# A change to a kernel

A Trainium2 kernel in Tile. Each change is traced through the code before it is run; then its result is given, and at the end why.

## The inputs

The reference program's inputs, by name, type and shape:

~~~text
x: float32 [128, 128, 2048]
itok_B_0_15: int32 [128]
itok_B_8_3872: int32 [128]
L0_cond_weights: float32 [16, 128, 128]
L1_cond_log_dt: float32 [128]
L1_cond_C: float32 [128, 64, 2]
L1_cond_log_A_real: float32 [128, 64]
L1_cond_A_imag: float32 [128, 64]
L1_cond_D: float32 [128]
~~~

## The kernel

This version passes the check below.

~~~python
import math
from contextlib import ExitStack, nullcontext
import concourse.bass as bass
import concourse.tile as tile
from concourse import mybir
from concourse.masks import make_identity
F32 = mybir.dt.float32
FR = mybir.dt.float32r
I32 = mybir.dt.int32
U8 = mybir.dt.uint8
AF = mybir.ActivationFunctionType
ALU = mybir.AluOpType
PSUM = bass.MemoryType.PSUM
DRAM = bass.MemoryType.DRAM
P = 128
NB = 128
T = 2048
SEGS = (4, 4)
NSEG = len(SEGS)
HG = 8
NPIECE = 16
NREP = 32
FILL = (4, 4)
PRIO = 200
PACE = 4
GEN1 = 5
PINS = "av"
SWAP = [k ^ 1 for k in range(32)]
NST = 64
SEG0 = [2 * P * sum(SEGS[:k]) for k in range(NSEG)]
MAGIC = 12582912.0
LOG2E = 1.4426950408889634
LN2_HI = 0.693359375
LN2_LO = -2.12194440e-4
def _inv2pi():
    v = 1.0 / (2.0 * math.pi)
    c1 = math.floor(v * 2**14) / 2**14
    c2 = math.floor((v - c1) * 2**26) / 2**26
    return c1, c2, v - c1 - c2
C1, C2, C3 = _inv2pi()
def _body(ctx, tc, x, cond, lens, w0, log_dt, cmat, log_ar, a_im, dvec, out):
    nc = tc.nc
    H = P
    const = ctx.enter_context(tc.tile_pool(name="const", bufs=1))
    dram = ctx.enter_context(tc.tile_pool(name="dram", bufs=1, space=DRAM))
    ps_y = ctx.enter_context(tc.tile_pool(name="ps_y", bufs=1, space=PSUM))
    ps_u = ctx.enter_context(tc.tile_pool(name="ps_u", bufs=2, space=PSUM))
    ps_a = ctx.enter_context(tc.tile_pool(name="ps_a", bufs=4, space=PSUM))
    xin_pool = ctx.enter_context(tc.tile_pool(name="xin", bufs=3))
    wb_pool = ctx.enter_context(tc.tile_pool(name="wb", bufs=4))
    xt_d = [dram.tile([H, P, n, P], F32, name=f"xt{s}") for s, n in enumerate(2 * m for m in SEGS)]
    kp_d = dram.tile([H, 383], F32, name="kp_d")
    rep_d = [dram.tile([NREP, HG, 383], F32, name=f"rep{g}") for g in range(H // HG)]
    tab_d = dram.tile([H // HG, P, 6, HG * 16], F32, name="tab_d")
    car_d = [dram.tile([H, P, NB], F32, name=f"car{s}") for s in range(NSEG - 1)]
    ident = const.tile([P, P], F32, name="ident")
    make_identity(nc, ident)
    lr = const.tile([P, H], F32, name="lr")
    li = const.tile([P, H], F32, name="li")
    mask = [const.tile([P, 2, m, NB], U8, name=f"mask{s}") for s, m in enumerate(SEGS)]
    gidx = const.tile([1, NB], I32, name="gidx")
    wsb = const.tile([P, 16, P], F32, name="wsb")
    def bcast(src, n):
        return bass.AP(tensor=src.tensor, offset=src.offset, ap=[[0, P], [1, n]])
    pinned = [False]
    picks = []
    def pin(ins):
        return tc.keep_in_program_order(ins) if pinned[0] else ins
    def dma(*args):
        return pin(nc.sync.dma_start(*args))
    def mm(*args, **kw):
        return pin(nc.tensor.matmul(*args, **kw))
    def tr(*args):
        return pin(nc.tensor.transpose(*args))
    def acopy(*args):
        return pina(nc.scalar.copy(*args))
    def vec(op, *args):
        return pinv(getattr(nc.vector, op)(*args))
    def pina(ins):
        return tc.keep_in_program_order(ins) if pinned[0] and "a" in PINS else ins
    def pinv(ins):
        return tc.keep_in_program_order(ins) if pinned[0] and "v" in PINS else ins
    class First:
        def __init__(self, s, pools):
            self.s, self.pools = s, pools
            self.nch = 2 * SEGS[s]
            self.bs = P // self.nch
            self.ng = NB // self.bs
            self.banks = self.nch // 4
            self.xb = 8 // self.nch
            self.n = NB * self.banks
            self.at = 0
            self.fetched = 0
            self.xi, self.wb = {}, {}
            self.stage = None
        def fetch(self):
            s, b0 = self.s, self.fetched * self.xb
            if b0 >= NB:
                return
            assert self.fetched <= (self.at // self.banks) // self.xb + 2
            self.fetched += 1
            ts = self.nch * P
            xi = xin_pool.tile([P, self.xb, ts], F32, tag="xi", name=f"xi{s}_{b0}")
            dma(xi, x[b0 : b0 + self.xb, :, SEG0[s] : SEG0[s] + ts].rearrange("b c t -> c b t"))
            for k in range(self.xb):
                b = b0 + k
                wb = wb_pool.tile([P, P], F32, tag="wb", name=f"wb{s}_{b}")
                with tc.issue_after(picks[-4].ins) if len(picks) >= 4 else nullcontext():
                    at = nc.gpsimd.value_load(gidx[0:1, b : b + 1], min_val=0, max_val=15 * P)
                    picks.append(
                        pin(nc.gpsimd.tensor_copy(wb, wsb.rearrange("p k d -> p (k d)")[:, bass.ds(at, P)]))
                    )
                self.xi[b], self.wb[b] = xi[:, k], wb
        def unit(self, ahead=2):
            b, half = divmod(self.at, self.banks)
            g, bi = divmod(b, self.bs)
            if bi == 0 and half == 0:
                self.stage = self.pools[g % len(self.pools)].tile([P, H, self.nch, self.bs], F32, tag="stage", name=f"stage{self.s}_{g}")
            while self.fetched <= b // self.xb + ahead and self.fetched * self.xb < NB:
                self.fetch()
            ps = ps_a.tile([P, 4, P], F32, tag="aux", name=f"l0_{self.s}_{b}_{half}")
            for k in range(4):
                c = half * 4 + k
                mm(ps[:, k, :], self.xi[b][:, c * P : (c + 1) * P], self.wb[b], start=True, stop=True)
            acopy(self.stage[:, :, half * 4 : half * 4 + 4, bi].rearrange("p d c -> p c d"), ps)
            self.at += 1
            if bi == self.bs - 1 and half == self.banks - 1:
                stores.extend((self.s, g, self.stage, k) for k in range(NPIECE))
    stores = []
    def store():
        if stores:
            s, g, stage, k = stores.pop(0)
            q = H // NPIECE
            hs = slice(k * q, (k + 1) * q)
            dma(
                xt_d[s][hs, :, g, :].rearrange("h t n -> t h n"),
                stage[:, hs].rearrange("p h c b -> p h (c b)"),
            )
    def prep(pool, tabp):
        v = nc.vector
        def small(name, w=NST, dt=F32, tag=None):
            return pool.tile([P, w], dt, tag=tag or name, name=name)
        nc.sync.dma_start(wsb, w0.rearrange("k c d -> c k d"))
        v.tensor_tensor(wsb, wsb, ident[:, None, :].to_broadcast([P, 16, P]), ALU.add)
        nc.sync.dma_start(gidx, cond.rearrange("(o b) -> o b", o=1))
        v.tensor_scalar(gidx, gidx, P, None, ALU.mult)
        yield
        lni = small("ci2", NB, I32)
        nc.sync.dma_start(lni, bcast(lens, NB))
        lnf = small("lnf", NB)
        v.tensor_copy(lnf, lni)
        ti = small("ti", T // P, I32)
        nc.gpsimd.iota(ti, [[P, T // P]], base=0, channel_multiplier=1)
        tf = small("tf", T // P)
        v.tensor_copy(tf, ti)
        for s in range(NSEG):
            for c in range(2 * SEGS[s]):
                k = SEG0[s] // P + c
                v.tensor_scalar(mask[s][:, c % 2, c // 2, :], lnf, tf[:, k : k + 1], None, ALU.is_gt)
        yield
        ldt = small("ldt", 1)
        nc.sync.dma_start(ldt, log_dt.rearrange("(h o) -> h o", o=1))
        cc = small("cc", 2 * NST)
        nc.sync.dma_start(cc, cmat.rearrange("h n r -> h (n r)"))
        la = small("la")
        nc.sync.dma_start(la, log_ar)
        ai = small("ai")
        nc.sync.dma_start(ai, a_im)
        def exp_parts(xv, w, tag):
            n, r, u = (pool.tile([P, 16 * NST], F32, tag="b4", bufs=6, name=f"e{k}_{tag}")[:, :w] for k in range(3))
            v.tensor_scalar(r, xv, -87.0, 88.0, ALU.max, ALU.min)
            v.tensor_scalar(n, r, LOG2E, MAGIC, ALU.mult, ALU.add)
            v.tensor_scalar(n, n, -MAGIC, None, ALU.add)
            v.scalar_tensor_tensor(r, n, -LN2_HI, r, ALU.mult, ALU.add)
            v.scalar_tensor_tensor(r, n, -LN2_LO, r, ALU.mult, ALU.add)
            v.tensor_scalar(u, r, 1.0 / 5040, None, ALU.mult)
            for k in (720, 120, 24, 6, 2):
                v.scalar_tensor_tensor(u, u, 1.0 / k, r, ALU.add, ALU.mult)
            v.scalar_tensor_tensor(r, u, 1.0, r, ALU.add, ALU.mult)
            sc = pool.tile([P, 16 * NST], I32, tag="b4", bufs=6, name=f"i_{tag}")
            v.tensor_scalar(sc[:, :w], n, 127.0, 8388608.0, ALU.add, ALU.mult)
            return r, sc[:, :w].bitcast(F32)
        def rnd(dst, src, grid=1.0):
            v.tensor_scalar(dst, src, MAGIC * grid, None, ALU.add)
            v.tensor_scalar(dst, dst, -MAGIC * grid, None, ALU.add)
        dt = small("dt", 1)
        p_, s_ = exp_parts(ldt, 1, "dt")
        v.scalar_tensor_tensor(dt, p_, 1.0, s_, ALU.add, ALU.mult)
        ea = small("ea")
        p_, s_ = exp_parts(la, NST, "la")
        v.scalar_tensor_tensor(ea, p_, 1.0, s_, ALU.add, ALU.mult)
        re = small("re")
        v.tensor_scalar(re, ea, dt[:, 0:1], -1.0, ALU.mult, ALU.mult)
        th = small("th")
        v.tensor_scalar(th, ai, dt[:, 0:1], None, ALU.mult)
        yield
        th1r = small("th1", NST, FR)
        v.tensor_copy(th1r, th)
        th1 = th1r.bitcast(F32)
        th2 = small("th2")
        v.tensor_sub(th2, th, th1)
        a0 = small("a0")
        a1 = small("a1")
        a2 = small("a2")
        fhi = small("fhi")
        flo = small("flo")
        v.tensor_scalar(a0, th1, C1, None, ALU.mult)
        rnd(a1, a0)
        v.tensor_sub(a0, a0, a1)
        v.tensor_scalar(a1, th2, C1, None, ALU.mult)
        v.scalar_tensor_tensor(a1, th1, C2, a1, ALU.mult, ALU.add)
        v.tensor_scalar(a2, th2, C2, None, ALU.mult)
        v.scalar_tensor_tensor(a2, th, C3, a2, ALU.mult, ALU.add)
        v.tensor_add(fhi, a0, a1)
        rnd(fhi, fhi, 2.0**-12)
        v.tensor_sub(a0, a0, fhi)
        v.tensor_add(a0, a0, a1)
        v.tensor_add(flo, a0, a2)
        yield
        NP9 = 9 * NST
        ang = pool.tile([P, 2, NP9], F32, tag="ang", name="ang")
        g = ang[:, 0, :]
        q = ang[:, 1, :]
        for k in range(9):
            v.tensor_scalar(g[:, k * NST : (k + 1) * NST], fhi, float(2**k), None, ALU.mult)
        rnd(q, g)
        v.tensor_sub(g, g, q)
        for k in range(9):
            gk = g[:, k * NST : (k + 1) * NST]
            v.scalar_tensor_tensor(gk, flo, float(2**k), gk, ALU.mult, ALU.add)
        rnd(q, g)
        v.tensor_sub(g, g, q)
        v.tensor_scalar(q, g, 0.25, None, ALU.add)
        tmp = pool.tile([P, 16 * NST], F32, tag="b4", bufs=6, name="tmp9")[:, :NP9]
        rnd(tmp, q)
        v.tensor_sub(q, q, tmp)
        v.tensor_scalar(ang, ang, 2.0 * math.pi, None, ALU.mult)
        v.tensor_scalar(ang, ang, -3.1415925, 3.1415925, ALU.max, ALU.min)
        yield
        sh = small("sh")
        nc.scalar.activation(sh, g[:, :NST], AF.Sin, scale=0.5)
        nc.scalar.activation(ang, ang, AF.Sin)
        sn, cs = g, q
        rem = pool.tile([P, 16 * NST], F32, tag="b4", bufs=6, name="rem")[:, :NP9]
        for k in range(9):
            v.tensor_scalar(rem[:, k * NST : (k + 1) * NST], re, float(2**k), None, ALU.mult)
        p_, s_ = exp_parts(rem, NP9, "mag")
        er = small("er")
        v.tensor_scalar(a0, s_[:, :NST], -1.0, None, ALU.add)
        v.tensor_mul(a1, p_[:, :NST], s_[:, :NST])
        v.tensor_add(a0, a0, a1)
        v.tensor_mul(a0, a0, cs[:, :NST])
        v.tensor_mul(a1, sh, sh)
        v.scalar_tensor_tensor(er, a1, -2.0, a0, ALU.mult, ALU.add)
        v.scalar_tensor_tensor(rem, p_, 1.0, s_, ALU.add, ALU.mult)
        v.tensor_mul(sn, sn, rem)
        v.tensor_mul(cs, cs, rem)
        yield
        def pw(k):
            return cs[:, k * NST : (k + 1) * NST], sn[:, k * NST : (k + 1) * NST]
        ccv = cc.rearrange("p (n r) -> p n r", r=2)
        c0, c1 = ccv[:, :, 0], ccv[:, :, 1]
        ei = pw(0)[1]
        nr, ni, csr, csi, cpr = (
            small(n, tag=t) for n, t in (("nr", "th"), ("ni", "th2"), ("csr", "flo"), ("csi", "la"), ("cpr", "re"))
        )
        cpi = small("cpi")
        v.tensor_mul(nr, c0, er)
        v.tensor_mul(a0, c1, ei)
        v.tensor_sub(nr, nr, a0)
        v.tensor_mul(ni, c0, ei)
        v.tensor_mul(a0, c1, er)
        v.tensor_add(ni, ni, a0)
        den = small("den", tag="fhi")
        v.tensor_mul(den, ea, ea)
        v.tensor_mul(a0, ai, ai)
        v.tensor_add(den, den, a0)
        v.tensor_mul(csr, ni, ai)
        v.tensor_mul(a0, nr, ea)
        v.tensor_sub(csr, csr, a0)
        v.tensor_mul(csi, ni, ea)
        v.tensor_mul(a0, nr, ai)
        v.tensor_add(csi, csi, a0)
        v.tensor_scalar(csi, csi, -1.0, None, ALU.mult)
        v.reciprocal(a1, den)
        v.tensor_mul(csr, csr, a1)
        v.tensor_mul(csi, csi, a1)
        yield
        def cmul(o_r, o_i, x_r, x_i, y_r, y_i, t):
            v.tensor_mul(o_r, x_r, y_r)
            v.tensor_mul(t, x_i, y_i)
            v.tensor_sub(o_r, o_r, t)
            v.tensor_mul(o_i, x_r, y_i)
            v.tensor_mul(t, x_i, y_r)
            v.tensor_add(o_i, o_i, t)
        l1r, l1i = pw(0)
        cmul(cpr, cpi, csr, csi, l1r, l1i, a0)
        gr, gi, hr, hi, zr, zi = (pool.tile([P, 16, NST], F32, tag="b4", bufs=6, name=f"pw{k}") for k in range(6))
        def scratch():
            return pool.tile([P, 8, NST], F32, tag="t2", name="ctmp")
        def cmul16(o, x, y):
            y = [a[:, None, :].to_broadcast([P, 8, NST]) for a in y]
            ctmp = scratch()
            for k in range(2):
                c = slice(8 * k, 8 * k + 8)
                cmul(o[0][:, c], o[1][:, c], x[0][:, c], x[1][:, c], *y, ctmp)
        def powers(o_r, o_i, k0):
            ctmp = scratch()
            v.memset(o_r[:, 0, :], 1.0)
            v.memset(o_i[:, 0, :], 0.0)
            b_r, b_i = pw(k0)
            v.tensor_copy(o_r[:, 1, :], b_r)
            v.tensor_copy(o_i[:, 1, :], b_i)
            for lev in range(1, 4):
                n = 2**lev
                b_r, b_i = (a[:, None, :].to_broadcast([P, n, NST]) for a in pw(k0 + lev))
                cmul(o_r[:, n : 2 * n, :], o_i[:, n : 2 * n, :], o_r[:, :n, :], o_i[:, :n, :],
                     b_r, b_i, ctmp[:, :n, :])
        powers(gr, gi, 0)
        yield
        powers(hr, hi, 4)
        yield
        def emit_table(idx, rows, name):
            tab = tabp.tile([P, H, 16], F32, tag="tab", name=f"tab_{name}")
            for qd in range(4):
                asm = pool.tile([P, 4, NST, 2], F32, tag="t2", name=f"asm_{name}_{qd}")
                for r, (src, f) in enumerate(rows):
                    v.tensor_scalar(asm[:, :, :, r], src[:, qd * 4 : qd * 4 + 4, :], f, None, ALU.mult)
                pt = ps_y.tile([P, 4, H], F32, tag=f"y{qd % 2}", name=f"pt_{name}_{qd}")
                for k in range(4):
                    nc.tensor.transpose(pt[:, k, :], asm[:, k].rearrange("p n r -> p (n r)"), ident)
                nc.scalar.copy(tab[:, :, qd * 4 : qd * 4 + 4].rearrange("p h k -> p k h"), pt)
                yield tab
            if idx is not None:
                nc.sync.dma_start(
                    tab_d[:, :, idx, :].rearrange("g p n -> p g n"),
                    tab.rearrange("p (g h) k -> p g (h k)", h=HG),
                )
        def run_table(holder, *args):
            for tab in emit_table(*args):
                holder[0] = tab
                yield
        hold = [None]
        yield from run_table(hold, 4, ((hr, 2.0), (hi, -2.0)), "a1c")
        a1c = hold[0]
        cmul16((zr, zi), (gr, gi), (csr, csi))
        yield
        yield from run_table(hold, None, ((zr, 1.0), (zi, 1.0)), "cg")
        cg = hold[0]
        zt = pool.tile([P, 127], F32, tag="zt", name="zt")
        v.memset(zt, 0.0)
        nc.sync.dma_start(kp_d[:, 0:127], zt)
        d1 = pool.tile([1, H], F32, tag="d1", name="d1")
        nc.sync.dma_start(d1, dvec.rearrange("(o h) -> o h", o=1))
        v.tensor_scalar(d1, d1, 1.0, None, ALU.add)
        for q4 in range(4):
            kp = ps_u.tile([16, 32, 16], F32, tag="u", name=f"kp{q4}")
            hq = slice(q4 * 32, q4 * 32 + 32)
            for k in range(32):
                h = q4 * 32 + k
                nc.tensor.matmul(kp[:, k, :], a1c[:, h, :], cg[:, h, :], start=True, stop=True)
            ksb = pool.tile([16, 32, 16], F32, tag="t2", name=f"ksb{q4}")
            nc.scalar.copy(ksb, kp)
            v.tensor_add(ksb[0:1, :, 0], ksb[0:1, :, 0], d1[:, hq])
            nc.sync.dma_start(kp_d[hq, 127:383].rearrange("h (i j) -> i h j", j=16), ksb)
            yield
        cmul16((zr, zi), (hr, hi), (cpr, cpi))
        yield
        yield from run_table(hold, 0, ((gr, 1.0), (gr, 1.0)), "gr")
        yield from run_table(hold, 1, ((gi, 1.0), (gi, 1.0)), "gi")
        yield from run_table(hold, 2, ((zr, 1.0), (zi, 1.0)), "a1b")
        yield from run_table(hold, 3, ((zi, -1.0), (zr, 1.0)), "a2b")
        yield from run_table(hold, 5, ((hi, -2.0), (hr, -2.0)), "a2c")
        asm = pool.tile([P, 4, NST, 2], F32, tag="t2", name="asm_l")
        b_r, b_i = pw(8)
        for r in range(2):
            v.tensor_copy(asm[:, 0, :, r], b_r)
            v.tensor_scalar(asm[:, 1, :, r], b_i, 2.0 * r - 1.0, None, ALU.mult)
        pt = ps_y.tile([P, 4, H], F32, tag="y0", name="pt_l")
        for k in range(2):
            nc.tensor.transpose(pt[:, k, :], asm[:, k].rearrange("p n r -> p (n r)"), ident)
        nc.scalar.copy(lr, pt[:, 0, :])
        nc.scalar.copy(li, pt[:, 1, :])
        yield
    stage_pool = ctx.enter_context(tc.tile_pool(name="stage", bufs=1))
    with ExitStack() as st:
        stage_pool0 = st.enter_context(tc.tile_pool(name="stage0", bufs=1))
        prep_pool = st.enter_context(tc.tile_pool(name="prep", bufs=1))
        tab_pool = st.enter_context(tc.tile_pool(name="tabp", bufs=2))
        gen = prep(prep_pool, tab_pool)
        next(gen)
        first = First(0, (stage_pool0, stage_pool))
        done = False
        for k in range(first.n):
            first.unit()
            store()
            if k % PACE == 0 and not done and next(gen, 0) == 0:
                done = True
        for _ in gen:
            pass
        for _ in range(2):
            store()
    with ExitStack() as st:
        xs_pool = st.enter_context(tc.tile_pool(name="xs", bufs=3))
        s_pool = st.enter_context(tc.tile_pool(name="st", bufs=2))
        xr_pool = st.enter_context(tc.tile_pool(name="xr", bufs=3))
        o_pool = st.enter_context(tc.tile_pool(name="o", bufs=2))
        w_pool = st.enter_context(tc.tile_pool(name="wts", bufs=2))
        g_pool = st.enter_context(tc.tile_pool(name="gen", bufs=1))
        units = [(s, h) for s in range(NSEG) for h in range(H)]
        U = {}
        def w_load(s, h0):
            if s == 0 and h0 % HG == 0:
                dma(
                    rep_d[h0 // HG],
                    bass.AP(tensor=kp_d[0:1, 0:1].tensor, offset=kp_d[h0 : h0 + 1, 0:1].offset,
                            ap=[[0, NREP], [383, HG], [1, 383]]),
                )
            if h0 % HG == 0:
                tabs = w_pool.tile([P, 6, HG, 16], F32, tag="tabs", name=f"tabs{s}_{h0}")
                dma(tabs.rearrange("p a h k -> p a (h k)"), tab_d[h0 // HG])
                U["tabs"] = tabs
            traw = g_pool.tile([P, 2, 256], F32, tag="traw", bufs=2, name=f"traw{s}_{h0}")
            for q in range(0, P, NREP):
                r0 = rep_d[h0 // HG][0:1, h0 % HG : h0 % HG + 1, 127 - q : 128 - q]
                dma(
                    traw[q : q + NREP],
                    bass.AP(tensor=r0.tensor, offset=r0.offset, ap=[[HG * 383 - 1, NREP], [383, 2], [1, 256]]),
                )
            U[(s, h0, "l")] = (U["tabs"], traw)
        def w_gen(s, h0):
            tabs, traw = U[(s, h0, "l")]
            k0 = h0 % HG
            tmp = g_pool.tile([P, 2, 16, 16], F32, tag="gtmp", name=f"gtmp{s}_{h0}")
            d3 = [P, 16, 16]
            made = []
            for a1, a2, rev, name in ((2, 3, True, "bt"), (4, 5, False, "cr")):
                o = g_pool.tile([P, 2, 16, 16], F32, tag=name, name=f"{name}{s}_{h0}")
                made.append(o)
                if name == "cr":
                    U[(s, h0, "g")] = (traw, *made)
                for k in range(2):
                    x1, x2, g1, g2 = (tabs[:, i, k0 + k, :] for i in (a1, a2, 0, 1))
                    if rev:
                        x1, x2, g1, g2 = (a[:, ::-1] for a in (x1, x2, g1, g2))
                    i1, i2 = (a[:, :, None].to_broadcast(d3) for a in (x1, x2))
                    j1, j2 = (a[:, None, :].to_broadcast(d3) for a in (g1, g2))
                    yield pin(nc.gpsimd.tensor_tensor(o[:, k], i1, j1, ALU.mult))
                    yield pin(nc.gpsimd.tensor_tensor(tmp[:, k], i2, j2, ALU.mult))
                yield pin(nc.gpsimd.tensor_tensor(o, o, tmp, ALU.add))
        gens = []
        def gen_some(k):
            while gens and k > 0:
                if next(gens[0], None) is None:
                    gens.pop(0)
                else:
                    k -= 1
        def w_parts(s, h0, name, shape, src):
            hi = w_pool.tile(shape, FR, tag=name + "h", name=f"{name}h{s}_{h0}")
            acopy(hi, src)
            lo = w_pool.tile(shape, FR, tag=name + "l", name=f"{name}l{s}_{h0}")
            for k in range(2):
                w = U.setdefault((s, h0 + k, "w"), {})
                w[name + "h"], w[name + "l"] = hi[:, k], lo[:, k]
            return lambda: vec("tensor_sub", lo, src, hi.bitcast(F32))
        def w_split_b(s, h0):
            bt = U[(s, h0, "g")][1]
            pb = ps_a.tile([P, 2, 2, P], F32, tag="aux", name=f"pb{s}_{h0}")
            for k in range(2):
                for half in range(2):
                    tr(pb[:, k, half, :], bt[:, k, half * 8 : half * 8 + 8, :].rearrange("p i j -> p (i j)"), ident)
            los.append(w_parts(s, h0, "b", [P, 2, 2, P], pb))
        def w_split_tc(s, h0):
            traw, bt, cr = U.pop((s, h0, "g"))
            U.pop((s, h0, "l"))
            los.append(w_parts(s, h0, "t", [P, 2, 256], traw))
            los.append(w_parts(s, h0, "c", [P, 2, 256], cr.rearrange("p h i j -> p h (i j)")))
        los = []
        def w_split_lo():
            while los:
                los.pop(0)()
        def load(u):
            s, h = u
            nch = 2 * SEGS[s]
            xr = xr_pool.tile([P, nch, P], F32, tag="xr", name=f"xr{s}_{h}")
            dma(xr, xt_d[s][h])
            U[(*u, "xr")] = xr
        def carry_load(u):
            s, h = u
            sr = s_pool.tile([P, SEGS[s], NB], F32, tag="sr", bufs=3, name=f"sr{s}_{h}")
            if s > 0:
                dma(sr[:, 0, :], car_d[s - 1][h])
            U[(*u, "sr")] = sr
        def split(u):
            s, h = u
            m = SEGS[s]
            bs = P // (2 * m)
            xr = U.pop((*u, "xr")).rearrange("p g (c r b) -> p g c r b", r=2, b=bs)
            xp = xs_pool.tile([P, 2, m, NB], F32, tag="xp", bufs=4, name=f"xp{s}_{h}")
            for r in range(2):
                acopy(
                    xp[:, r].rearrange("p c (g b) -> p c g b", b=bs),
                    xr[:, :, :, r, :].rearrange("p g c b -> p c g b"),
                )
            xh = xs_pool.tile([P, 2, m * NB], FR, tag="xh", name=f"xh{s}_{h}")
            for r in range(2):
                acopy(xh[:, r], xp[:, r].rearrange("p c b -> p (c b)"))
            U[(*u, "x")] = (xp, xh)
        def split_lo(u):
            s, h = u
            xp, xh = U[(*u, "x")]
            xl = xs_pool.tile([P, 2, SEGS[s] * NB], FR, tag="xl", name=f"xl{s}_{h}")
            for r in range(2):
                vec("tensor_sub", xl[:, r], xp[:, r].rearrange("p c b -> p (c b)"), xh[:, r].bitcast(F32))
            U[(*u, "x")] = (xp, xh, xl)
        def bmm(u):
            w = U[(*u, "w")]
            xp, xh, xl = U[(*u, "x")]
            pu = ps_u.tile([P, SEGS[u[0]], NB], F32, tag="u", name=f"u{u[0]}_{u[1]}")
            puf = pu.rearrange("p c b -> p (c b)")
            ops = [(w["bh"], xh), (w["bh"], xl), (w["bl"], xh)]
            k = 0
            for r in range(2):
                for a, b in ops:
                    mm(puf, a[:, r, :], b[:, r, :], start=k == 0, stop=k == 5, skip_group_check=True)
                    k += 1
            U[(*u, "u")] = pu
        def chain(u, k):
            s, h = u
            last = k == SEGS[s] - 1
            if k >= SEGS[s] or (last and s == NSEG - 1):
                return
            pu, sr = U[(*u, "u")], U[(*u, "sr")]
            dst = sr[:, k + 1, :] if not last else s_pool.tile([P, NB], F32, tag="co", bufs=3, name=f"co{s}_{h}")
            with tc.high_priority(offset=PRIO):
                if s == 0 and k == 0:
                    acopy(dst, pu[:, k, :])
                else:
                    sw = s_pool.tile([P, NB], F32, tag="sw", name=f"sw{s}_{h}_{k}")
                    vec("stream_shuffle", sw, sr[:, k, :], SWAP)
                    vec("scalar_tensor_tensor", dst, sr[:, k, :], lr[:, h : h + 1], pu[:, k, :], ALU.mult, ALU.add)
                    vec("scalar_tensor_tensor", dst, sw, li[:, h : h + 1], dst, ALU.mult, ALU.add)
            if last:
                U[(*u, "co")] = dst
        def carry_store(u):
            s, h = u
            co = U.pop((*u, "co"), None)
            if co is not None:
                dma(car_d[s][h], co)
        def ssplit(u):
            s, h = u
            m = SEGS[s]
            sr = U[(*u, "sr")]
            k0 = 1 if s == 0 else 0
            sh = s_pool.tile([P, m, NB], FR, tag="sh", name=f"sh{s}_{h}")
            sl = s_pool.tile([P, m, NB], FR, tag="sl", name=f"sl{s}_{h}")
            acopy(sh[:, k0:], sr[:, k0:])
            pin(nc.gpsimd.tensor_sub(sl[:, k0:], sr[:, k0:], sh[:, k0:].bitcast(F32)))
            U[(*u, "s")] = (sh, sl, k0)
        def tmm(u, part):
            w = U[(*u, "w")]
            xp, xh, xl = U[(*u, "x")]
            if part == 0:
                U[(*u, "y")] = tuple(
                    ps_y.tile([P, SEGS[u[0]], NB], F32, tag=f"y{r}", name=f"y{r}_{u[0]}_{u[1]}") for r in range(2)
                )
            dst, c, r, start = ((0, 0, 0, True), (1, 1, 0, True), (1, 0, 1, False))[part]
            d = U[(*u, "y")][dst].rearrange("p c b -> p (c b)")
            for k, (a, b) in enumerate(((w["th"], xh), (w["th"], xl), (w["tl"], xh))):
                mm(d, a[:, c * P : (c + 1) * P], b[:, r, :], start=start and k == 0, stop=False, skip_group_check=True)
        def cmm(u, par):
            w = U[(*u, "w")]
            sh, sl, k0 = U[(*u, "s")]
            d = U[(*u, "y")][par][:, k0:].rearrange("p c b -> p (c b)")
            for k, (a, b) in enumerate(((w["ch"], sh), (w["ch"], sl), (w["cl"], sh))):
                mm(d, a[:, par * P : (par + 1) * P], b[:, k0:].rearrange("p c b -> p (c b)"),
                   start=False, stop=k == 2, skip_group_check=True)
        def merge(u, par):
            xp = U[(*u, "x")][0]
            vec("copy_predicated", xp[:, par], mask[u[0]][:, par], U[(*u, "y")][par])
        def outz(u, part):
            s, h = u
            nch = 2 * SEGS[s]
            if part >= nch // 2:
                return
            xp = U[(*u, "x")][0]
            if part == 0:
                U[(*u, "o")] = o_pool.tile([P, nch, P], F32, tag="o", name=f"o{s}_{h}")
            if part % 2 == 0:
                U[(*u, "z")] = ps_a.tile([P, 4, P], F32, tag="aux", name=f"z{s}_{h}_{part}")
            o, z = U[(*u, "o")], U[(*u, "z")]
            for k in range(2):
                c = 2 * part + k
                tr(z[:, c % 4, :], xp[:, c % 2, c // 2, :], ident)
            if part % 2 == 1:
                acopy(o[:, part * 2 - 2 : part * 2 + 2, :], z)
        def out_store(u):
            s, h = u
            o = U[(*u, "o")]
            dma(out[:, h, SEG0[s] : SEG0[s] + 2 * P * SEGS[s]], o.rearrange("p c t -> p (c t)"))
            for key in ("w", "x", "u", "sr", "s", "y", "o", "z"):
                U.pop((*u, key), None)
        n = len(units)
        def at(i, f, *args):
            if 0 <= i < n:
                f(units[i], *args)
        def pair(i, f):
            if 0 <= i < n and units[i][1] % 2 == 0:
                f(*units[i])
        pinned[0] = True
        for i in (0, 2):
            pair(i, w_load)
        gens.append(w_gen(0, 0))
        gen_some(99)
        for i in range(4):
            at(i, load)
        for i in range(2):
            at(i, carry_load)
            at(i, split)
            at(i, split_lo)
        pair(0, w_split_b)
        pair(0, w_split_tc)
        w_split_lo()
        pair(4, w_load)
        gens.append(w_gen(0, 2))
        gen_some(99)
        at(0, bmm)
        for k in range(4):
            at(0, chain, k)
        at(0, ssplit)
        first = None
        for i, u in enumerate(units):
            s, h = u
            if h == 0 and s + 1 < NSEG:
                first = First(s + 1, (stage_pool,))
                period = (H - 8) // first.ng
            todo = 0
            if first is not None:
                g, ph = divmod(h, period)
                if g < first.ng:
                    nf = FILL[s]
                    np_ = period - nf
                    if ph < np_:
                        want = NPIECE - (NPIECE * (ph + 1)) // np_
                        while len(stores) > want:
                            store()
                        if ph == np_ - 1:
                            while first.fetched * first.xb < min(NB, first.at // first.banks + 3 * first.xb):
                                first.fetch()
                    else:
                        ph -= np_
                        todo = (32 * (ph + 1)) // nf - (32 * ph) // nf
                else:
                    store()
                    store()
            else:
                store()
                store()
            def l0(left):
                nonlocal todo
                want = (todo_all * left) // 7
                while todo > want:
                    first.unit()
                    todo -= 1
            todo_all = todo
            at(i + 4, load)
            at(i - 1, carry_store)
            at(i - 2, out_store)
            at(i + 2, carry_load)
            at(i - 1, merge, 0)
            at(i - 1, merge, 1)
            at(i + 2, split)
            at(i + 1, bmm)
            for k in range(4):
                at(i + 1, chain, k)
            at(i + 2, split_lo)
            l0(6)
            at(i, tmm, 0)
            at(i - 1, outz, 0)
            l0(5)
            pair(i + 2, w_split_b)
            pair(i + 4, lambda *u: gens.append(w_gen(*u)))
            gen_some(GEN1)
            at(i, tmm, 1)
            at(i - 1, outz, 1)
            l0(4)
            at(i, tmm, 2)
            at(i + 1, ssplit)
            at(i - 1, outz, 2)
            pair(i + 2, w_split_tc)
            w_split_lo()
            pair(i + 6, w_load)
            l0(3)
            at(i, cmm, 0)
            at(i - 1, outz, 3)
            l0(2)
            at(i, cmm, 1)
            gen_some(5 - GEN1)
            l0(1)
            l0(0)
            if h == H - 1 and first is not None:
                assert first.at == first.n
                first = None
        at(n - 1, merge, 0)
        at(n - 1, merge, 1)
        for part in range(4):
            at(n - 1, outz, part)
        at(n - 2, out_store)
        at(n - 1, out_store)
_INS = ["x", "itok_B_0_15", "itok_B_8_3872", "L0_cond_weights", "L1_cond_log_dt", "L1_cond_C",
        "L1_cond_log_A_real", "L1_cond_A_imag", "L1_cond_D"]
def kernel(**inputs):
    import numpy as np
    import concourse.bacc as bacc
    from concourse.bass_utils import run_bass_kernel_spmd
    nc = bacc.Bacc("TRN2", target_bir_lowering=False, num_devices=1)
    arrays, args = {}, []
    for name in _INS:
        a = np.ascontiguousarray(inputs[name])
        arrays[f"in_{name}"] = a
        args.append(nc.dram_tensor(f"in_{name}", a.shape, mybir.dt.from_np(a.dtype), kind="ExternalInput").ap())
    args.append(nc.dram_tensor("out_0", (NB, P, T), F32, kind="ExternalOutput").ap())
    with ExitStack() as es:
        tc = es.enter_context(tile.TileContext(nc))
        with ExitStack() as ctx:
            _body(ctx, tc, *args)
    r = run_bass_kernel_spmd(nc, [arrays], core_ids=[0])
    return r.results[0]["out_0"]
~~~

## The check

Each version is built for the chip and then run in the instruction-level simulator with its race detector on. The run must end, and the outputs must be finite and agree with the reference within bounds. A version can fail by a data race, a semaphore race, a deadlock, NaN or inf, wrong values, a read of memory that it has not written, or a refusal by the build. The simulator fills memory that was never written with NaN and refuses most reads of bytes that still belong to an earlier tile. Tile gives a tile its slot at its first write; tiles of one tag take their slots in the order in which the code first writes them, while other ready work may be reordered; a deadlock over slots is found when the kernel is built. The race detector takes semaphore waits and drains, with what follows from them, as order. Queue order serves between TensorE's matmuls and transposes, except in the row-tile case below; on another engine it does not order a compute instruction's write after an earlier compute instruction's read, whatever the distance. It also counts as data races, when nothing orders them, two engines on one PSUM bank and 32-partition quadrant, reads included; two matmuls from different row tiles of one tiling mode into one bank and quadrant; and two Pool instructions in which different Q7 cores both read or both write the same 16 partitions, the cores being counted from each operand's start partition. A wait on an engine's compute instruction covers its earlier compute instructions. Most reads of SBUF or PSUM bytes last written under another tensor's name are refused, padding included.

## Change 1, to the kernel above

~~~diff
--- before.py
+++ after.py
@@ -477,8 +477,8 @@
             los.append(w_parts(s, h0, "c", [P, 2, 256], cr.rearrange("p h i j -> p h (i j)")))
         los = []
         def w_split_lo():
-            while los:
-                los.pop(0)()
+            if los:
+                return los.pop(0)()
         def load(u):
             s, h = u
             nch = 2 * SEGS[s]
@@ -491,7 +491,7 @@
             if s > 0:
                 dma(sr[:, 0, :], car_d[s - 1][h])
             U[(*u, "sr")] = sr
-        def split(u):
+        def split_x(u):
             s, h = u
             m = SEGS[s]
             bs = P // (2 * m)
@@ -502,7 +502,11 @@
                     xp[:, r].rearrange("p c (g b) -> p c g b", b=bs),
                     xr[:, :, :, r, :].rearrange("p g c b -> p c g b"),
                 )
-            xh = xs_pool.tile([P, 2, m * NB], FR, tag="xh", name=f"xh{s}_{h}")
+            U[(*u, "x")] = xp
+        def split_h(u):
+            s, h = u
+            xp = U[(*u, "x")]
+            xh = xs_pool.tile([P, 2, SEGS[s] * NB], FR, tag="xh", name=f"xh{s}_{h}")
             for r in range(2):
                 acopy(xh[:, r], xp[:, r].rearrange("p c b -> p (c b)"))
             U[(*u, "x")] = (xp, xh)
@@ -510,9 +514,9 @@
             s, h = u
             xp, xh = U[(*u, "x")]
             xl = xs_pool.tile([P, 2, SEGS[s] * NB], FR, tag="xl", name=f"xl{s}_{h}")
+            U[(*u, "x")] = (xp, xh, xl)
             for r in range(2):
-                vec("tensor_sub", xl[:, r], xp[:, r].rearrange("p c b -> p (c b)"), xh[:, r].bitcast(F32))
-            U[(*u, "x")] = (xp, xh, xl)
+                yield vec("tensor_sub", xl[:, r], xp[:, r].rearrange("p c b -> p (c b)"), xh[:, r].bitcast(F32))
         def bmm(u):
             w = U[(*u, "w")]
             xp, xh, xl = U[(*u, "x")]
@@ -525,21 +529,22 @@
                     mm(puf, a[:, r, :], b[:, r, :], start=k == 0, stop=k == 5, skip_group_check=True)
                     k += 1
             U[(*u, "u")] = pu
-        def chain(u, k):
+        def chain(u, k, fill=lambda: None):
             s, h = u
             last = k == SEGS[s] - 1
             if k >= SEGS[s] or (last and s == NSEG - 1):
                 return
             pu, sr = U[(*u, "u")], U[(*u, "sr")]
             dst = sr[:, k + 1, :] if not last else s_pool.tile([P, NB], F32, tag="co", bufs=3, name=f"co{s}_{h}")
-            with tc.high_priority(offset=PRIO):
-                if s == 0 and k == 0:
-                    acopy(dst, pu[:, k, :])
-                else:
-                    sw = s_pool.tile([P, NB], F32, tag="sw", name=f"sw{s}_{h}_{k}")
-                    vec("stream_shuffle", sw, sr[:, k, :], SWAP)
-                    vec("scalar_tensor_tensor", dst, sr[:, k, :], lr[:, h : h + 1], pu[:, k, :], ALU.mult, ALU.add)
-                    vec("scalar_tensor_tensor", dst, sw, li[:, h : h + 1], dst, ALU.mult, ALU.add)
+            if s == 0 and k == 0:
+                acopy(dst, pu[:, k, :])
+            else:
+                sw = s_pool.tile([P, NB], F32, tag="sw", name=f"sw{s}_{h}_{k}")
+                vec("stream_shuffle", sw, sr[:, k, :], SWAP)
+                vec("scalar_tensor_tensor", dst, sr[:, k, :], lr[:, h : h + 1], pu[:, k, :], ALU.mult, ALU.add)
+                fill()
+                vec("scalar_tensor_tensor", dst, sw, li[:, h : h + 1], dst, ALU.mult, ALU.add)
+                fill()
             if last:
                 U[(*u, "co")] = dst
         def carry_store(u):
@@ -614,13 +619,17 @@
         gen_some(99)
         for i in range(4):
             at(i, load)
+        for i in range(3):
+            at(i, carry_load)
+            at(i, split_x)
+            at(i, split_h)
         for i in range(2):
-            at(i, carry_load)
-            at(i, split)
-            at(i, split_lo)
+            for _ in split_lo(units[i]):
+                pass
         pair(0, w_split_b)
         pair(0, w_split_tc)
-        w_split_lo()
+        for _ in range(3):
+            w_split_lo()
         pair(4, w_load)
         gens.append(w_gen(0, 2))
         gen_some(99)
@@ -666,33 +675,41 @@
             at(i + 4, load)
             at(i - 1, carry_store)
             at(i - 2, out_store)
-            at(i + 2, carry_load)
-            at(i - 1, merge, 0)
+            at(i + 3, carry_load)
             at(i - 1, merge, 1)
-            at(i + 2, split)
             at(i + 1, bmm)
-            for k in range(4):
-                at(i + 1, chain, k)
-            at(i + 2, split_lo)
+            xlo = split_lo(units[i + 2]) if i + 2 < n else iter(())
+            def lo_x():
+                next(xlo, None)
+            def lo_w():
+                w_split_lo()
             l0(6)
+            at(i + 1, chain, 0, lo_w if h % 2 else lambda: None)
             at(i, tmm, 0)
             at(i - 1, outz, 0)
             l0(5)
             pair(i + 2, w_split_b)
             pair(i + 4, lambda *u: gens.append(w_gen(*u)))
             gen_some(GEN1)
+            at(i + 1, chain, 1, lo_x)
             at(i, tmm, 1)
             at(i - 1, outz, 1)
             l0(4)
+            pair(i + 2, w_split_tc)
+            pair(i + 5, w_load)
             at(i, tmm, 2)
-            at(i + 1, ssplit)
             at(i - 1, outz, 2)
-            pair(i + 2, w_split_tc)
-            w_split_lo()
-            pair(i + 6, w_load)
             l0(3)
+            if h % 2 == 0:
+                lo_w()
+            at(i + 1, chain, 2)
             at(i, cmm, 0)
             at(i - 1, outz, 3)
+            at(i + 1, chain, 3)
+            at(i, merge, 0)
+            at(i + 3, split_x)
+            at(i + 1, ssplit)
+            at(i + 3, split_h)
             l0(2)
             at(i, cmm, 1)
             gen_some(5 - GEN1)
@@ -701,7 +718,6 @@
             if h == H - 1 and first is not None:
                 assert first.at == first.n
                 first = None
-        at(n - 1, merge, 0)
         at(n - 1, merge, 1)
         for part in range(4):
             at(n - 1, outz, part)
~~~

### Trace

1. Hunks in the diff's order.
 - `w_split_lo`: empties `los` before, pops at most one closure now.
 - `split` is divided into `split_x` (`xp`) and `split_h` (`xh`).
 - `split_lo` becomes a generator with one `xl` half per `next`; `U[(*u, "x")]` is set at its start.
 - `chain` takes `fill`, loses `high_priority`, and calls `fill()` twice, in the `else` arm only.
 - Prologue: `carry_load`, `split_x`, `split_h` for units 0..2, `split_lo` for 0..1, three calls of `w_split_lo`.
 - Main loop: `carry_load` at i+3 (tag `sr`, 3 slots), `split_x`/`split_h` at i+3 (`xp` 4 slots, `xh` 3), chain steps spread out, `w_split_tc` before `tmm` 2, `w_load` at i+5 instead of i+6 (`traw`, 2 slots), merge 0 moved to iteration i.
 - Tail: merge 0 of the last unit dropped.

2. Prologue. `w_split_b` pushes b0; `w_split_tc` pushes t0 and c0. `for _ in range(3): w_split_lo()` pops all three. `los` is empty before `at(0, bmm)`, so `bl`, `tl` and `cl` of pair 0 are written. This closes.

3. `xp` slots. At iteration i, `split_x(i+3)` writes the fourth tile after `xp(i-1)`. The last readers of `xp(i-1)` are the transposes in `outz(i-1, 0..3)`, and `at(i - 1, outz, 3)` stands before `at(i + 3, split_x)`. `xh(i+3)` takes the slot of `xh(i)`, last read by `tmm(i, 2)`, which is earlier in the same iteration; `cmm` reads `sh` and `sl` instead. Both close.

4. `sr` slots. Within a segment, `sr(i+3)` takes the slot of `sr(i)`, last read by `ssplit(i)` in iteration i-1. For s=1, `carry_load` starts at i=125 with `car_d[0][0]`, stored at i=1. Closed by `dma(car_d[s][h], co)`.

5. Merge 0 at iteration i. It reads y0 of unit i and overwrites `xp[:, 0]`. y0 is last written by `cmm(i, 0)`, just above. `tmm` reads `xh` and `xl`, already split from `xp`. The only x transposes of unit i come in iteration i+1. `cmm(i, 1)` writes tag `y1`, another tile and bank. The last unit gets merge 0 inside the loop, so the tail deletion closes too.

6. `xl` generator. Do both halves always get emitted? `at(i + 1, chain, 1, lo_x)` reaches the `else` arm for k=1 in either segment, so `fill()` runs twice and both `xl[:, r]` of unit i+2 are traced. `bmm(i+2)` follows in iteration i+1. For i = 254 there is no unit i+2; `iter(())` covers it. This closes.

7. Weight remainders. Are three closures popped for every three pushed? An even iteration pushes b, t, c for pair i+2, and `if h % 2 == 0: lo_w()` pops one. The other two must come from `at(i + 1, chain, 0, lo_w if h % 2 else lambda: None)` in the odd iteration. In segment 0, up to i=125, that call has s == 0 and k == 0, so it runs
 `if s == 0 and k == 0: acopy(dst, pu[:, k, :])`
 and both `fill()` lines are in the `else` arm. Nothing is popped.
 By hand:
 - i=0: push b2 t2 c2, pop b2; left [t2, c2].
 - i=1: nothing.
 - i=2: push b4 t4 c4, pop t2; left [c2, b4, t4, c4].
 - i=4: push b6 t6 c6, pop c2.
 - i=6: push b8 t8 c8, pop b4.
 - i=8: pop t4.
 The backlog grows by two per pair through segment 0 up to i=126. In segment 1 pops match pushes (one plus two), so the backlog stays until the end.

8. First consequence. `at(i, tmm, 0)` at i=2 reads `w["tl"]` of pair 2. Its only writer is the t2 closure, traced later in iteration 2 after `l0(3)`. So three `tmm` parts name a tile that no earlier instruction writes. Likewise `bmm(4)` at i=3 reads `bl` of pair 4, written only at i=6. With a slot given at the first write, these matmuls precede the write that would give the slot. What the builder does with such a read is not visible in the printed lines. If it reaches execution, it is a read of unwritten bytes.

9. Second consequence: does the delay also hold slots that pinned queues need? `traw` has `bufs=2`. `w_load` at odd iterations: traw(6) at i=1, traw(8) at i=3. The order 0, 2, 4, 6, 8 makes traw(8) the second successor of traw(4) in a two-slot tag. The readers of traw(4) are the `th` copy in iteration 2 and the t4 subtraction, `vec("tensor_sub", lo, src, ...)`, traced at i=8. traw(6) is live too: t6 is later still, after c4 and b6. So the DMA that first writes traw(8) waits for the t4 subtraction.

10. Can t4 run while that DMA waits? `dma` is pinned: `pin(nc.sync.dma_start(*args))`, so `load(8)`, issued on sync at i=4, stays behind `w_load(8)` of i=3. xr(8) feeds `split_x(8)` at i=5, then `xh(8)`, then the `xl(8)` subtractions emitted in iteration 6 through `lo_x`. Those are pinned on Vector (`"v" in PINS`) and stand before t4 of iteration 8. The cycle is: traw(8) DMA → t4 subtraction → `xl(8)` subtraction → `xh(8)` → xr(8) DMA → traw(8) DMA. Reordering cannot break it, since sync, Scalar and Vector are all kept in program order here. Execution skew does not matter either.

11. The PSUM tag `aux` adds to it. Each pb tile is held until its b remainder runs: pb(4) to i=6, pb(6) until i=12, and each later one longer. Four slots are shared with the z tiles and the `First` tiles, so they would be exhausted as well. The Trainium skill's statement that a VectorE or ScalarE queue is strict FIFO agrees with the pinning: a subtraction placed later cannot overtake to free a slot.

12. w_gen(i+4) at even i uses tabs loaded at i-1 or earlier (prologue for pairs 0, 2, 4, 6), so moving to `i + 5` leaves producers ahead of readers. `gen_some(5)` per iteration drains the ten steps of a pair before `w_split_tc`. This closes.

13. Weighing. The fault is one misplaced `fill`: before i=127 segment 0 never pops the t and c remainders on odd iterations. It has two certain effects. One is a read of `tl(2)` ahead of its write, met first in program order. The other is a slot cycle through `traw` and pinned queues, found when the kernel is built and so before any simulated read. Unless the builder rejects the early read as such, the expected first report is the deadlock; an unwritten-memory report is the main rival. A pass is not credible.

Verdict before the run: it deadlocks (chance of passing: 3 in 100).

### Result

The version deadlocked.

~~~text
DeadlockException: Deadlock detected!
Tile wb1_4_5398 (needed by I-5408, InstTensorCopy from kernel.py::111) is waiting for a slot of tag 'wb' of pool 'wb' (bufs=4); all of that tag's slots are held by wb1_0_5172, wb1_1_5185, wb1_2_5198, wb1_3_5340.
Tile cr0_4_4395 (needed by I-4396, InstTensorTensor from kernel.py::448) is waiting for a slot of tag 'cr' of pool 'gen' (bufs=1); all of that tag's slots are held by cr0_2_4265.
If the tiles on a line above must be live at the same time, raise bufs= for their tag or give some of them another tag.
  line 739, in kernel: with ExitStack() as es:
~~~

## Trying a fix

Step 7 found it; the tag that fails is `cr`, not step 9's `traw`. cr0_4 (bufs=1, written at i=1) needs cr0_2 free, but c2 pops at i=4. The wb1_4 line likely follows. Both `fill()` calls belong in the copy arm, where iteration 1 needs them.

~~~diff
--- before.py
+++ after.py
@@ -539,4 +539,6 @@
             if s == 0 and k == 0:
                 acopy(dst, pu[:, k, :])
+                fill()
+                fill()
             else:
                 sw = s_pool.tile([P, NB], F32, tag="sw", name=f"sw{s}_{h}_{k}")
~~~

Each odd iteration now pops t and c before `gen_some` writes the next `cr` and before `w_load` takes the `traw` slot; three pops match three pushes. The reads of `tl`, `cl` and `bl` follow their writes. No tile or space is added. Recounted, `xp`, `xh`, `sr` and `aux` find their slots released by earlier code, also where segment 1 begins. What remains is a race hidden behind the deadlock in the moved merges and splits. Chance of passing: 86 in 100.

The patched version passed the check.

The run confirms that filling in the copy arm cures the fault; the patched version was not run on a chip. It adds no wait beyond the change's own plan, but in segment 0 both subtractions follow the copy back to back instead of being spread between chain steps. "Each odd iteration now pops t and c" fails at i=255: nothing is pending. The `wb` wait came from the same stall: no line of the patch touches that tag, and the wait is gone. No race was found behind the deadlock in the moved merges and splits.

## Why change 1 failed

The rule is a slot freed only after its tile's last access, here a read, with pinned program order: code and message agree. One route back: at i=2 `w_split_tc` copies the new `cr` on Scalar before `split_h` of unit 5, whose `xl` subtractions at i=3 precede c2 on Vector. Before the change, `while los:` drained c2 at i=0, ahead of that write.

On a chip. The build stops while the instructions are being ordered, so no program exists and nothing reaches a chip.

The trace in hindsight. The forecast was right, and step 7 decided it: the `fill()` calls sit only in the `else` arm. The cycle it followed was another one: steps 9 and 10 trace `traw(8)` against the t4 subtraction of i=8, while the reported one is met already at i=1. That `traw` cycle recounts correctly but is not reported.

Step 12's "This closes" is false: the ten generator steps do finish in time, but the last five write the next `cr` tile at i=1, three iterations before c2 is popped.

Step 8's early reads of `tl` and `bl` recount correctly. As a separate failure they were not run; the patched version writes both before use. The same pops remove the `traw` and `aux` backlogs. Step 13's doubt about which report comes first is settled.

To carry over. When deferred reads are spread over callbacks, check every branch that may skip the callback. Then compare the last deferred read of each tile, `bufs=1` tags first, with the first write of the later tile that takes its slot and the pinned queues between them.
